# A change to a kernel

A Trainium2 kernel in raw Bass. Each change is traced through the code before it is run; then its result is given, and at the end why.

## The kernel

This version passes the check below. Parts that the changes do not touch are left out, as marked.

~~~python
from contextlib import ExitStack
import numpy as np
import concourse.bass as bass
from concourse import mybir
ALU = mybir.AluOpType
ACT = mybir.ActivationFunctionType
AX = mybir.AxisListType.X
F32 = mybir.dt.float32
F32R = mybir.dt.float32r
F16 = mybir.dt.float16
BF16 = mybir.dt.bfloat16
U32 = mybir.dt.uint32
I32 = mybir.dt.int32
P = 128
# ... lines 15 to 17 left out
        for _ in range(steps):
# ... lines 19 to 33 left out
def adaln_two_layer_kernel(nc, query, Wq0, bq0, Wk0, bk0, Wv0, bv0, Wo0, bo0, conv_w, conv_b, W_fc, W_proj, c0, wmod0,
                           Wq1, bq1, Wk1, bk1, Wv1, bv1, Wu1, bu1, Wo1, bo1, scale1, Wg, W1, W2, W3, c1, wmod1, out):
    B, S, E = query.shape
    H0, _, KS = conv_w.shape
    D0 = E // H0
    H1, D1 = 8, E // 8
    F = W_fc.shape[0]
    NX, _, HID = W1.shape
    T = S // P
    C = E // P
    FC = F // P
    HC = HID // P
    G = 2
    TG = T // G
    N = S // G
    TILES = H0 * T
    NK = H0 - 1
    NMOD = 6 * E
# ... lines 52 to 75 left out
    with ExitStack() as ctx:
        def sb(name, shape, dt=F32):
            return ctx.enter_context(nc.sbuf_tensor(name, shape, dt))
        def sem(name):
            return ctx.enter_context(nc.semaphore(name))
        ident = sb("ident", [P, P])
# ... lines 82 to 92 left out
        WfcT = sb("WfcT", [P, C, F])
        WprojT = sb("WprojT", [P, FC, E])
        Wg_sb = sb("Wg_sb", [P, C, NX])
        bq_col = sb("bq_col", [P, C])
        bk_col = sb("bk_col", [P, C])
        bv_row = sb("bv_row", [P, E])
        bo0_row = sb("bo0_row", [P, E])
        bqkvu_row = sb("bqkvu_row", [P, 4 * E])
        bo1_row = sb("bo1_row", [P, E])
        scale_row = sb("scale_row", [P, E])
        filt = sb("filt", [P, C, H0, KS])
        filt_h = [sb(f"filt_h{i}", [P, C, KS]) for i in range(2)]
        convb_row = sb("convb_row", [P, H0])
        siluT = sb("siluT", [P, 2, C, B])
        X = sb("X", [P, T, E])
# ... lines 108 to 118 stand in the diff
        rstd = sb("rstd", [P, T])
        V_head = [sb(f"V_head{i}", [P, T, VW], BF16) for i in range(2)]
        exp_bias = sb("exp_bias", [P, 2])
        neg_max = sb("neg_max", [P, 2])
        row_inv = sb("row_inv", [P, T, H0])
        KV = [sb(f"KV{i}", [P, C, P]) for i in range(2)]
        kv_new = sb("kv_new", [P, C, P])
        V_rest = kv_new[:, 0, :].rearrange("p (t d) -> p t d", d=D0)
# ... lines 127 to 133 left out
        before = sb("before", [P, P], BF16)
# ... lines 135 to 142 left out
        KB = 256
# ... lines 144 to 146 left out
        arena = sb("arena", [P, 64 * KB])
        def at(kib, *shape, space=work):
            n = int(np.prod(shape))
            flat = space[:, int(kib * KB):int(kib * KB) + n]
            if len(shape) == 1:
                return flat
            if len(shape) == 2:
                return flat.rearrange("p (a b) -> p a b", b=shape[1])
            if len(shape) == 3:
                return flat.rearrange("p (a b c) -> p a b c", b=shape[1], c=shape[2])
# ... lines 157 to 168 stand in the diff
        P_both = [p.bitcast(F16) for p in P_buf]
        PT_both = [at(48 + 4 * i, S, space=arena).bitcast(F16).rearrange("p (t q) -> p t q", q=P) for i in range(RINGP)]
        P_hi = [p[:, 0:2 * KB].bitcast(F16) for p in P_buf]
        P_lo = [p[:, 2 * KB:4 * KB].bitcast(F16) for p in P_buf]
        PT_buf = [at(48 + 4 * i, S, space=arena) for i in range(RINGP)]
# ... lines 174 to 179 left out
        Q_hi = at(0, C, S, space=split)
        Q_lo = at(8, C, S, space=split)
        Kt_hi = [at(16 + 8 * i, C, S, space=split) for i in range(2)]
        Kt_lo = [at(32 + 8 * i, C, S, space=split) for i in range(2)]
        Kt = [Hn[:, :, :].rearrange("p (c a) e -> p c (a e)", c=C), hT[:, :, :]]
        hid = at(0, FC, GT)
# ... lines 186 to 237 left out
        XF = [Hn[:, :, :], hT[:, :, :].rearrange("p c (a e) -> p (c a) e", e=E), at(44, T, E), X[:, :, :]]
        gb_rows = MOD[:, 0, 0:B, :]
        score_c = ctx.enter_context(nc.psum_tensor("score_c", [P, 1024], F32))
        pv_banks = [ctx.enter_context(nc.psum_tensor(f"pv_bank{i}", [P, 512], F32)) for i in range(2)]
        bank = [score_c[:, 0:512], score_c[:, 512:1024], pv_banks[0][:, :], pv_banks[1][:, :]]
        score_a = ctx.enter_context(nc.psum_tensor("score_a", [P, 1024], F32))
        score_b = ctx.enter_context(nc.psum_tensor("score_b", [P, 1024], F32))
        scores = [score_a, score_b, score_c]
        wide = [score_a[:, 0:512], score_a[:, 512:1024], score_b[:, 0:512], score_b[:, 512:1024]]
        first_ps = [bank[0], bank[1], wide[0], wide[1]]
        qkv_ps = [bank[0], bank[1]] + wide
        pv_tiles = [b.rearrange("p (k n) -> p k n", n=64)[:, 0:2, 0:VW] for b in bank[2:4]]
        s_ident = sem("s_ident")
# ... lines 251 to 256 stand in the diff
        s_silu_ps = sem("s_silu_ps")
        s_silu_sb = sem("s_silu_sb")
        s_modps = sem("s_modps")
        s_modcp = sem("s_modcp")
        s_modrow = sem("s_modrow")
        s_modst = sem("s_modst")
        s_const = sem("s_const")
        s_moda = sem("s_moda")
# ... lines 265 to 267 left out
        s_h0 = sem("s_h0")
        s_hT0_ps = sem("s_hT0_ps")
        s_hT0 = sem("s_hT0")
        s_x = sem("s_x")
# ... lines 272 to 282 left out
        s_vhead = sem("s_vhead")
# ... lines 284 to 356 left out
        s_yo = sem("s_yo")
        s_ys = [sem(f"s_ys{s}") for s in range(2)]
# ... lines 359 to 365 stand in the diff
                          (Wo1, WoT1, None)]
        wt_banks = []
        for i, (_, dst, slot) in enumerate(square_weights):
            blocks = [stage_sq[i][:, oc, ic * P:(ic + 1) * P] for ic in range(C) for oc in range(C)]
            wt_banks.append((blocks, dst[:, :, :] if slot is None else dst[:, :, slot * E:(slot + 1) * E]))
        for ic in range(C):
            for half in range(2):
                blocks = [stage_fc[:, 4 * half + k, ic * P:(ic + 1) * P] for k in range(4)]
                wt_banks.append((blocks, WfcT[:, ic:ic + 1, half * 512:(half + 1) * 512]))
        for pair in range(FC // 2):
            blocks = [stage_proj[:, oc, f * P:(f + 1) * P] for f in (2 * pair, 2 * pair + 1) for oc in range(C)]
            wt_banks.append((blocks, WprojT[:, 2 * pair:2 * pair + 2, :]))
        x_dram = query.rearrange("b (t p) e -> b p t e", p=P)
# ... lines 379 to 381 left out
        def group_rows(dram, n):
            return dram[n // G, :, n % G * TG:(n % G + 1) * TG, :]
        a_dram = heads_dram.rearrange("b (t p) e -> b p t e", p=P)
        res_dram = resid_dram.rearrange("b (t p) e -> b p t e", p=P)
# ... lines 386 to 393 stand in the diff
            def load_batch(b, g):
                tiles = slice(g * TG, (g + 1) * TG)
                sp.dma_start(X[:, tiles, :], x_dram[b, :, tiles, :]).then_inc(s_x, 16)
            def load_mod(b):
                for l in range(2):
                    sp.dma_start(MODV[b % 2][:, l, :, :], mod_rows_dram[l, b, :].rearrange(
                        "(m e) -> m e", e=E).partition_broadcast(P)).then_inc(s_md[b % 2], 16)
            def transpose_probs(t):
# ... lines 402 to 404 left out
                    sp.wait_ge(s_pv, t - RINGP + 1)
                sp.dma_start_transpose(PT_both[r], P_both[r]).then_inc(s_pt[r], 16)
# ... lines 407 to 413 stand in the diff
                    transpose_probs(t)
                sp.wait_ge(s_att, (b + 1) * T)
# ... lines 416 to 418 left out
            def load_rows(n):
                sp.dma_start(XB[n % 4], group_rows(x_dram, n)).then_inc(s_xb[n % 4], 16)
            def middle(n):
# ... lines 422 to 425 left out
                if 0 <= done < NG:
                    sp.wait_ge(s_h[3], done + 1)
                    sp.dma_start(group_rows(res_dram, done), XB[done % 4]).then_inc(s_xres, 16)
                    if done % 2 == 1 and done // G + 2 < B:
                        load_mod(done // G + 2)
# ... lines 431 to 460 left out
                block_out_weights(k, s, e, wait)
            sp.wait_ge(s_modrow, 1)
# ... lines 463 to 472 stand in the diff
            for b in range(B):
                attention_batch(b)
            sp.wait_ge(s_h0, 2 * (B + 1))
# ... lines 476 to 492 left out
            for b in range(B):
                sp.dma_start(gb_rows[:, b, :],
                             mod_rows_dram[1, b, 5 * E:6 * E].partition_broadcast(P)).then_inc(s_fin_in, 16)
# ... lines 496 to 503 left out
            for b in range(B):
                for g in range(G):
                    tiles = slice(g * TG, (g + 1) * TG)
                    sp.wait_ge(s_fin, b * T + (g + 1) * TG)
                    sp.dma_start(out_dram[b, :, tiles, :], XF[b][:, tiles, :]).then_inc(s_out, 16)
# ... lines 509 to 518 stand in the diff
            nc.gpsimd.drain()
            nc.gpsimd.affine_select(out=ident[:, :], in_=ident[:, :], compare_op=ALU.not_equal, fill=1.0, base=0,
                                    pattern=[[-1, P]], channel_multiplier=1)
            nc.gpsimd.affine_select(out=causal[:, :], in_=causal[:, :], compare_op=ALU.is_ge, fill=0.0, base=0,
# ... lines 523 to 527 left out
            nc.gpsimd.memset(every[:, :], 1.0)
            nc.gpsimd.tensor_tensor(before[:, :], causal[:, :], ident[:, :], ALU.subtract)
            nc.gpsimd.drain()
# ... lines 531 to 536 stand in the diff
                for c in range(C):
                    pool.wait_ge(s_ktap, b * (NK * C) + (h - 1) * C + c + 1)
                    tick(0)
                    for t in (2, 1):
# ... lines 541 to 546 left out
                        last = nc.gpsimd.tensor_tensor(Kt[i][:, c, :], Kt[i][:, c, :],
                                                       tap_mid if t == 1 and c == 0 else tap, ALU.add)
# ... lines 549 to 551 left out
            def split_keys(b, h, i):
                for c in range(C):
                    pool.wait_ge(s_kt_hi, b * (H0 * C) + h * C + c + 1)
                    nc.gpsimd.tensor_tensor(Kt_lo[i][:, c, :], Kt[i][:, c, :], Kt_hi[i][:, c, :].bitcast(F32),
                                            ALU.subtract).then_inc(s_kt_lo, 1)
            def split_v(b, h, i):
# ... lines 558 to 564 left out
                nc.gpsimd.tensor_tensor(part[2], V_rest, part[1], ALU.subtract).then_inc(s_vhead, 1)
# ... lines 566 to 586 left out
            for n in range(NG + 2):
                if n < NG:
                    for j in range(TG):
                        pool.wait_ge(s_p1sb, n * 2 * TG + 2 * j + 2)
                        nc.gpsimd.tensor_tensor(T1[:, j, :], T1[:, j, :], bqkvu_row[:, :], ALU.add).then_inc(s_t1, 1)
# ... lines 592 to 638 left out
        def _(pe):
            mm = nc.tensor.matmul
            pe.wait_ge(s_ident, 1)
            pe.wait_ge(s_silu_c, 1)
            for l in range(2):
                for c in range(C):
                    k = l * C + c
# ... lines 646 to 652 stand in the diff
                    pe.wait_ge(s_modcp, 3)
                for n in range(3):
                    for c in range(C):
                        last = mm(wide[n + 1][0:B, :], siluT[:, l, c, :],
# ... lines 657 to 668 stand in the diff
                    for j in range(TG):
                        last = nc.tensor.transpose(first_ps[2 * g + c][:, j * P:(j + 1) * P],
                                                   h0[:, g * TG + j, c * P:(c + 1) * P], ident[:, :])
                    last.then_inc(s_hT0_ps, 1)
            def project_qkv(b, units):
                for u in units:
# ... lines 675 to 678 left out
                    dst = qkv_ps[u % 6]
                    if u < 8:
                        w, oc, g = (WkT0, WqT0)[u // 4], u % 2, (u % 4) // 2
                        for c in range(C):
                            last = mm(dst, w[:, c, oc * P:(oc + 1) * P], hT[:, c, g * N:(g + 1) * N],
                                      start=(c == 0), stop=(c == C - 1))
                    else:
                        for k in range(2):
                            j = 2 * (u - 8) + k
                            for c in range(C):
                                last = mm(dst[:, k * E:(k + 1) * E], hT[:, c, j * P:(j + 1) * P], WvT0[:, c, :],
                                          start=(c == 0), stop=(c == C - 1))
                    last.then_inc(s_qkv_ps, 1)
            def score_tile(b, h, hs, qt):
                i, lt = hs % 2, hs * T + qt
                if qt == 0:
                    pe.wait_ge(s_kt_lo, b * (H0 * C) + h * C + C)
# ... lines 696 to 705 left out
            def times_v(b, h, hs, qt):
                i, lt, r = hs % 2, hs * T + qt, qt % RINGP
                t = b * TILES + h * T + qt
                if qt == 0:
                    pe.wait_ge(s_vhead, b * H0 + h + 1)
# ... lines 711 to 753 left out
            def heads_out(n):
                pe.wait_ge(s_al[n % 2], 16 * (n // 2 + 1))
                if n >= 2:
                    pe.wait_ge(s_at[1], (n - 1) * TG)
                    pe.wait_ge(s_kv, kv_count((n - 1) * TG - 1 - n % G))
# ... lines 759 to 762 left out
            def ffn_in(n):
                pe.wait_ge(s_hT[1], n * C + C)
                for f in range(FC):
# ... lines 766 to 770 left out
                    else:
                        pe.wait_ge(s_relu, n * FC + f - 3)
# ... lines 773 to 776 left out
            def ffn_out(n):
                pe.wait_ge(s_hid, (n + 1) * FC)
# ... lines 779 to 795 left out
            def linear_a(n, j):
# ... lines 797 to 800 left out
                elif n + 1 < NG:
                    pe.wait_ge(s_relu, (n + 2) * FC)
# ... lines 803 to 878 left out
            def ranks(b):
                pe.wait_ge(s_onehot, b + 1)
                pe.wait_ge(s_spk, min(2 * (b * G + 4), 2 * NG))
# ... lines 882 to 977 left out
            with pe.Fori(0, B) as b:
# ... lines 979 to 988 left out
                for h in range(H0 - 2, H0):
                    attention_head(b, h, h)
                project_qkv(b + 1, range(4))
                for qt in range(T - LAG, T):
                    times_v(b, H0 - 1, H0 - 1, qt)
# ... lines 994 to 996 left out
            experts()
        @block.scalar
# ... lines 999 to 1027 stand in the diff
                nc.scalar.drain()
                nc.scalar.activation(std[:, 0:TG], ln_var[:, 0:TG], ACT.Exp, scale=-0.5).then_inc(s_std[k], 1)
            def features(n, k, dst):
                for c in range(C):
                    act.wait_ge(s_hT_ps[k], n * C + c + 1)
                    copy(dst[:, c, :], bank[c][:, :]).then_inc(s_hT[k], 1)
# ... lines 1034 to 1038 left out
            def first_features(seen, g):
                for c in range(C):
                    act.wait_ge(s_hT0_ps, seen + g * C + c + 1)
                    copy(hT[:, c, g * N:(g + 1) * N], first_ps[2 * g + c]).then_inc(s_hT0, 1)
            def keys_hi(b, h, i, c):
                copy(Kt_hi[i][:, c, :], Kt[i][:, c, :]).then_inc(s_kt_hi, 1)
            def filter_head(h, i):
                copy(filt_h[i][:, :, :], filt[:, :, bass.ds(h, 1), :].rearrange("p c h t -> p c (h t)"))
            def first_tap(h, i, c):
                nc.scalar.activation(Kt[i][:, c, :], K_raw[:, c, 0:S], ACT.Copy,
                                     scale=filt[:, c, bass.ds(h, 1), 0]).then_inc(s_ktap, 1)
            def middle_tap(h):
                nc.scalar.activation(tap_mid, K_raw[:, 0, 1:1 + S], ACT.Copy,
                                     scale=filt[:, 0, bass.ds(h, 1), 1]).then_inc(s_mid, 1)
# ... lines 1053 to 1083 left out
            def project_out(n, layer):
                for j in range(TG):
# ... lines 1086 to 1088 left out
                    copy(AT[layer][j % 2].rearrange("p a b -> p (a b)"), bank[j % 2][:, 0:E]).then_inc(s_at[layer], 1)
            def ffn_in(n):
                for f in range(FC + 1):
                    k = n * FC + f
                    if f < FC:
# ... lines 1094 to 1096 left out
                        nc.scalar.activation(relu[f % 2], wide[(f + 2) % 4], ACT.Relu).then_inc(s_relu, 1)
# ... lines 1098 to 1104 left out
            def project1(n):
                for u in range(2 * TG):
# ... lines 1107 to 1111 left out
                    copy(T1[:, j, half * 512:(half + 1) * 512], bank[u % 2][:, :]).then_inc(s_p1sb, 1)
# ... lines 1113 to 1121 left out
            def silus(n, j):
                nc.scalar.activation(T1[:, j, 2 * E:4 * E], T1[:, j, 2 * E:4 * E], ACT.Silu).then_inc(s_silu1, 1)
            def copy_qk(n, j):
# ... lines 1125 to 1129 left out
                copy(kT[t % 3].rearrange("p a b -> p (a b)"), wide[t % 2][:, E:2 * E]).then_inc(s_qkT, 1)
# ... lines 1131 to 1149 left out
            def logits(n):
                features(n, 3, hT3)
                act.wait_ge(s_logit, n + 1)
                copy(gate[0][:, n % G * TG:(n % G + 1) * TG, :],
                     bank[2][:, 0:TG * NX].rearrange("p (t x) -> p t x", x=NX)).then_inc(s_logit_sb, 1)
            def middle(n):
# ... lines 1156 to 1182 left out
                if n >= 2 and n % 2 == 1:
                    act.wait_ge(s_gap, (n - 2) // G + 1)
                    nc.scalar.activation(top[:, 3, :], top[:, 2, :], ACT.Exp).then_inc(s_gexp, 1)
            def rows_hi(k, s):
                act.wait_ge(s_xt, k + 1)
                copy(x_hi[s].rearrange("p c n -> p (c n)"), bank[0][:, :]).then_inc(s_x_hi, 1)
            def weights_hi(s, i, seen):
                act.wait_ge(s_w12[s], seen)
                copy(W12_hi[s][:, C * i:C * i + C, :], W12s[s][:, C * i:C * i + C, :]).then_inc(s_w12_hi, 1)
            def out_weights_hi(s, seen):
                act.wait_ge(s_w3[s], seen)
                copy(W3_hi[s], W3s[s]).then_inc(s_w3_hi, 1)
            def hidden(k, hc, between, reused):
                n = HC * k + hc
                act.wait_ge(s_hx, n + 1)
                nc.scalar.activation(silu[hc % 2], wide[hc][:, 0:BLK], ACT.Silu).then_inc(s_silux, 1)
# ... lines 1199 to 1202 left out
                copy(G_hi[hc], wide[hc][:, 0:BLK]).then_inc(s_g_hi, 1)
# ... lines 1204 to 1226 left out
            def weigh_first(n):
                act.wait_ge(s_yg[n % RING], 16 * TOP * (n // RING + 1))
                if n >= 2:
# ... lines 1230 to 1237 stand in the diff
                for u in range(8):
                    oc, g = u % 2, (u % 4) // 2
                    act.wait_ge(s_qkv_ps, b * 12 + u + 1)
                    if u < 4:
                        dst, bias = K_raw[:, oc, 1 + g * N:1 + (g + 1) * N], bk_col
                    else:
                        dst, bias = QT[:, oc, g * N:(g + 1) * N], bq_col
                    nc.scalar.activation(dst, qkv_ps[u % 6], ACT.Identity, bias=bias[:, oc:oc + 1]).then_inc(s_qk_act, 1)
                nc.scalar.drain()
                for c in range(C):
                    copy(Q_hi[:, c, :], QT[:, c, :]).then_inc(s_q_hi, 1)
# ... lines 1249 to 1263 left out
                for h in range(H0 - 2, H0):
# ... lines 1265 to 1271 left out
        def _(dve):
            V_ = nc.vector
            for k in range(NBK):
                V_.memset(count[:, k:k + 1], float(k))
            for x in range(NX):
                V_.memset(region[:, x:x + 1], float(x * REGION))
                V_.memset(free_row[:, x:x + 1], float(x * REGION))
            V_.memset(blockdiag[:, :], 0.0)
            for x in range(NX):
                V_.memset(rank_bonus[:, x:x + 1], float(NX - x))
# ... lines 1282 to 1309 stand in the diff
                sq = square_y[:, 0:n]
                V_.scalar_tensor_tensor(out=sq, in0=guess, scalar=-0.5, in1=guess, op0=ALU.mult, op1=ALU.mult)
                V_.drain()
                V_.scalar_tensor_tensor(out=sq, in0=v, scalar=eps, in1=sq, op0=ALU.add, op1=ALU.mult)
                V_.drain()
                V_.scalar_tensor_tensor(out=root, in0=sq, scalar=1.5, in1=guess, op0=ALU.add, op1=ALU.mult)
                V_.drain()
            def norm(n, k, dst):
                l, m, mod, x = k // 2, 3 * (k % 2), MODV[n // G % 2], XB[n % 4]
# ... lines 1319 to 1328 left out
                if k == 3 and n >= 4:
                    dve.wait_ge(s_scat, TOP * T * 16 * (n // G - 1))
                for j in range(TG):
                    V_.scalar_tensor_tensor(out=dst[:, j, :], in0=x[:, j, :], scalar=mv[:, j, 0:1],
# ... lines 1333 to 1335 left out
                for j in range(TG):
                    last = V_.scalar_tensor_tensor(out=dst[:, j, :], in0=dst[:, j, :], scalar=rstd[:, j:j + 1],
                                                   in1=mod[:, l, m, :], op0=ALU.mult, op1=ALU.add)
                last.then_inc(s_h[k], 1)
                V_.drain()
            def first_centre(b, j):
                return V_.scalar_tensor_tensor(out=h0[:, j, :], in0=X[:, j, :], scalar=mv[:, j, 0:1],
                                               in1=MODA[:, bass.ds(b, 1), 1, :].rearrange("p a e -> p (a e)"),
                                               op0=ALU.subtract, op1=ALU.mult)
            def first_scale(b, j):
                return V_.scalar_tensor_tensor(out=h0[:, j, :], in0=h0[:, j, :], scalar=rstd[:, j:j + 1],
                                               in1=MODA[:, bass.ds(b, 1), 0, :].rearrange("p a e -> p (a e)"),
# ... lines 1348 to 1354 stand in the diff
                V_.drain()
# ... lines 1356 to 1364 stand in the diff
                    last = first_scale(0, j)
                    if j % TG == TG - 1:
                        last.then_inc(s_h0, 1)
            def convolve_first_head(b):
                dve.wait_ge(s_qk_act, b * 8 + 4)
                for c in range(C):
                    V_.tensor_scalar(Kt[0][:, c, :], K_raw[:, c, 0:S], filt[:, c, 0, 0:1], None, ALU.mult)
                for t in (1, 2):
                    V_.drain()
                    for c in range(C):
                        last = V_.scalar_tensor_tensor(out=Kt[0][:, c, :], in0=K_raw[:, c, t:t + S],
                                                       scalar=filt[:, c, 0, t:t + 1], in1=Kt[0][:, c, :],
                                                       op0=ALU.mult, op1=ALU.add)
                        if t == 2:
                            last.then_inc(s_k0, 1)
            def largest(b, h, hs, qt):
# ... lines 1381 to 1384 left out
                V_.scalar_tensor_tensor(out=exp_bias[:, i:i + 1], in0=neg_max[:, i:i + 1],
                                        scalar=convb_row[:, bass.ds(h, 1)], in1=convb_row[:, bass.ds(h, 1)],
                                        op0=ALU.subtract, op1=ALU.add).then_inc(s_max, 1)
# ... lines 1388 to 1394 left out
            def sums(b, h, qt, whole):
                dve.wait_ge(s_pv, b * TILES + h * T + qt + 2)
                pv = pv_tiles[qt // 2 % 2]
                V_.reduce_sum(A[:, qt:qt + 2, bass.ds(h * D0, D0)],
                              pv[:, :, 1:VW].rearrange("p k (v d) -> p k d v", v=VP), AX)
                V_.reciprocal(row_inv[:, qt:qt + 2, bass.ds(h, 1)], pv[:, :, 0:1]).then_inc(s_sums, 1)
                if whole:
                    V_.drain()
                    for k in range(qt, qt + 2):
                        heads = A[:, k, :].rearrange("p (h d) -> p h d", d=D0)
                        V_.tensor_tensor(heads, heads, row_inv[:, k, :].unsqueeze(2).to_broadcast([P, H0, D0]),
# ... lines 1406 to 1412 stand in the diff
                elif qt < 6:
                    if qt == 2:
# ... lines 1415 to 1418 left out
                    if qt % 2 == 1:
                        last.then_inc(s_h0, 1)
            def attention_head(b, h, hs):
                next_stats, last_head = hs == H0 - 2, hs == H0 - 1
                for qt in range(T):
                    if next_stats:
                        if qt == 0:
                            dve.wait_ge(s_x, b * 32 + 64)
                        V_.bn_stats(stats[:, qt, :], X[:, qt, :])
# ... lines 1428 to 1445 left out
            def project_out(n, layer, dsts, bias):
                for i in range(2):
                    part = XB[n % 4][:, 2 * i:2 * i + 2, :]
                    dve.wait_ge(s_op[layer], n * TG + 2 * i + 2)
                    V_.tensor_tensor(prod, dsts[i].rearrange("p (k e) -> p k e", k=2),
                                     bias[:, :].unsqueeze(1).to_broadcast([P, 2, E]),
                                     ALU.add).then_inc(s_op_used[layer], 1)
# ... lines 1453 to 1457 left out
            def heads_out(n):
                dve.wait_ge(s_xb[n % 4], 16 * (n // 4 + 1))
                dve.wait_ge(s_md[n // G % 2], 32 * (n // G // 2 + 1))
# ... lines 1461 to 1487 left out
            def activate1(n):
# ... lines 1489 to 1492 left out
                for j in range(TG):
                    V_.scalar_tensor_tensor(out=T1[:, j, 0:2 * E], in0=T1[:, j, 0:2 * E], scalar=0.0, in1=EX[:, j, :],
                                            op0=ALU.max, op1=ALU.add).then_inc(s_elu, 1)
# ... lines 1496 to 1507 left out
            def sum_key_values(n, j):
# ... lines 1509 to 1518 left out
                if t % T >= 1:
                    V_.tensor_tensor(kv_new[:, :, :], ps, diag, ALU.mult)
                    V_.drain()
                    V_.tensor_tensor(KV[(t + 1) % 2][:, :, :], KV[t % 2][:, :, :], kv_new[:, :, :],
                                     ALU.add).then_inc(s_kv, 1)
                else:
                    V_.tensor_tensor(KV[(t + 1) % 2][:, :, :], ps, diag, ALU.mult).then_inc(s_kv, 1)
                V_.drain()
            def mask(n, j):
                t = n * TG + j
                for c in range(C):
# ... lines 1530 to 1532 left out
                    V_.tensor_tensor(EM[:, c, :, :], bank[2 + c][:, :].rearrange("p (h n) -> p h n", h=4),
                                     causal[:, :].unsqueeze(1).to_broadcast([P, 4, P]), ALU.mult).then_inc(s_em, 1)
# ... lines 1535 to 1558 left out
            def choose(b):
# ... lines 1560 to 1573 left out
                dve.wait_ge(s_logit_sb, G * (b + 1))
# ... lines 1575 to 1584 left out
                V_.tensor_tensor(chosen[:, :, :], one1, one2, ALU.add).then_inc(s_onehot, 1)
# ... lines 1586 to 1674 left out
            def hidden(k, hc, between=None):
# ... lines 1676 to 1682 left out
                V_.tensor_tensor(G_lo[hc], wide[hc][:, 0:BLK], G_hi[hc].bitcast(F32), ALU.subtract).then_inc(s_g, 1)
            def keep_rows(k, s, stored):
# ... lines 1685 to 1687 left out
                V_.tensor_copy(yrow[s].rearrange("p t e -> p (t e)"), bank[2 + s][:, :]).then_inc(s_yo, 1)
# ... lines 1689 to 1710 left out
            def combine(n):
# ... lines 1712 to 1714 left out
                V_.scalar_tensor_tensor(out=y, in0=y, scalar=weight_all[:, b, T + j:T + j + 1], in1=weighed[n % 2],
                                        op0=ALU.mult, op1=ALU.add)
                V_.drain()
                V_.tensor_tensor(y, y, gb_rows[:, b, :], ALU.mult)
# ... lines 1719 to 1724 stand in the diff
                        V_.memset(K_raw[:, i, edge:edge + 1], 0.0)
                V_.drain()
                convolve_first_head(b)
                for c in range(C):
                    dve.wait_ge(s_q_hi, b * C + c + 1)
                    V_.tensor_tensor(Q_lo[:, c, :], QT[:, c, :], Q_hi[:, c, :].bitcast(F32),
                                     ALU.subtract).then_inc(s_q_lo, 1)
                for c in range(C):
# ... lines 1733 to 1738 stand in the diff
                    V_.tensor_tensor(V[:, j:j + 2, :], qkv_ps[u % 6].rearrange("p (k e) -> p k e", k=2),
                                     bv_row[:, :].unsqueeze(1).to_broadcast([P, 2, E]), ALU.add).then_inc(s_v, 1)
# ... lines 1741 to 1748 left out
                for h in range(H0 - 2, H0):
# ... lines 1750 to 1775 left out
    for i, (shape, dtype) in enumerate(_OUTS):
# ... lines 1777 to 1782 left out
~~~

## The check

Each version is built for the chip and then run in the instruction-level simulator with its race detector on. The run must end, and the outputs must be finite and agree with the reference within bounds. A version can fail by a data race, a semaphore race, a deadlock, NaN or inf, wrong values, a read of memory that it has not written, or a refusal by the build. The simulator fills memory that was never written with NaN and refuses most reads of bytes that still belong to an earlier tile.

## Change 1, to the kernel above

~~~diff
--- before.py
+++ after.py
@@ -108,11 +108,6 @@
         MOD = sb("MOD", [P, 2, 6, E])
         Hn = sb("Hn", [P, T, E])
         hT = sb("hT", [P, C, S])
-        c_rows = X[0:B, 0:2, :]
-        silu_rows = X[0:B, 2:4, :]
-        mod_rows = MOD[0:B, :, :, :].rearrange("b l m e -> b l (m e)")
-        mod_tmp = Hn[0:B, 0:4, :].rearrange("b (l i) e -> b l i e", l=2)
-        mod_tmp2 = Hn[0:B, 4:8, :].rearrange("b (l i) e -> b l i e", l=2)
         stats = sb("stats", [P, T, 6])
         mv = sb("mv", [P, T, 2])
         std = sb("std", [P, T])
@@ -157,12 +152,18 @@
             raise ValueError(shape)
         MODA = MOD[:, :, :, :].rearrange("p l m e -> p (l m) e")[:, 0:2 * (B + 1), :].rearrange(
             "p (b m) e -> p b m e", m=2)
-        h0 = at(8, T, E)
+        h0 = X
+        mod_rows = at(8, 2, NMOD)[0:B]
+        mod_tmp = at(32, 2, 2, E)[0:B]
+        mod_tmp2 = at(36, 2, 2, E)[0:B]
         levels = spike_levels(STEPS, BETA, THRESHOLD)
-        stage_sq = [at(2 * i, C, E) for i in range(9)]
-        stage_fc = at(18, FC, E)
-        stage_proj = hT[:, :, :]
-        stage_mod = [at(26 + 12 * l, C, NMOD) for l in range(2)]
+        stage_sq = [at(2 * i, C, E, space=arena) for i in range(9)]
+        stage_fc = at(18, FC, E, space=arena)
+        stage_proj = at(26, C, F, space=arena)
+        stage_mod = [at(34 + 12 * l, C, NMOD, space=arena) for l in range(2)]
+        c_rows = at(58, 2, E, space=arena)[0:B]
+        silu_rows = at(60, 2, E, space=arena)[0:B]
+        silu_wide = KV[1]
         QT = at(0, C, S)
         V = at(8, T, E)
         P_buf = [at(k, S) for k in (0, 4, 16, 20)]
@@ -251,6 +252,12 @@
         s_load = sem("s_load")
         s_table = sem("s_table")
         s_loadm = sem("s_loadm")
+        s_loadc = sem("s_loadc")
+        s_load_first = sem("s_load_first")
+        s_load_qkv = sem("s_load_qkv")
+        s_silu_wide = sem("s_silu_wide")
+        s_first_ps = sem("s_first_ps")
+        s_first_shift = sem("s_first_shift")
         s_wt_ps = sem("s_wt_ps")
         s_wt_sb = sem("s_wt_sb")
         s_silu_c = sem("s_silu_c")
@@ -359,7 +366,7 @@
         s_yg = [sem(f"s_yg{i}") for i in range(RING)]
         s_half = sem("s_half")
         s_fin = sem("s_fin")
-        NLOAD = 9 + 2 + 1
+        NLOAD = 6 + 2 + 1
         NTABLE = 2 + 8 + 1 + H0
         square_weights = [(Wq0, WqT0, None), (Wk0, WkT0, None), (Wv0, WvT0, None), (Wo0, WoT0, None),
                           (Wq1, WqkvuT1, 0), (Wk1, WqkvuT1, 1), (Wv1, WqkvuT1, 2), (Wu1, WqkvuT1, 3),
@@ -386,8 +393,19 @@
         block = ctx.enter_context(nc.Block())
         @block.sync
         def _(sp):
+            mod_src = [w.rearrange("(c p) n -> p c n", p=P) for w in (wmod0, wmod1)]
+            for l, c in enumerate((c0, c1)):
+                sp.dma_start(c_rows[:, l, :], c).then_inc(s_loadc, 16)
+            sp.dma_start(stage_mod[0][:, :, 0:2 * E], mod_src[0][:, :, 0:2 * E]).then_inc(s_load_first, 16)
+            for g in range(G):
+                sp.dma_start(X[:, g * TG:(g + 1) * TG, :],
+                             x_dram[0, :, g * TG:(g + 1) * TG, :]).then_inc(s_x, 16)
             for i, (w, _, _) in enumerate(square_weights):
-                sp.dma_start(stage_sq[i], w.rearrange("(o p) i -> p o i", p=P)).then_inc(s_load, 16)
+                sp.dma_start(stage_sq[i], w.rearrange("(o p) i -> p o i", p=P)
+                             ).then_inc(s_load_qkv if i < 3 else s_load, 16)
+                if i == 2:
+                    sp.dma_start(stage_mod[0][:, :, 2 * E:NMOD], mod_src[0][:, :, 2 * E:NMOD]).then_inc(s_loadm, 16)
+                    sp.dma_start(stage_mod[1], mod_src[1]).then_inc(s_loadm, 16)
             sp.dma_start(stage_fc, W_fc.rearrange("(o p) i -> p o i", p=P)).then_inc(s_load, 16)
             sp.dma_start(stage_proj, W_proj.rearrange("(o p) i -> p o i", p=P)).then_inc(s_load, 16)
             sp.dma_start(Wg_sb[:, :, :], Wg.rearrange("(c p) x -> p c x", p=P)).then_inc(s_load, 16)
@@ -407,7 +425,7 @@
                 if t < BLANKS:
                     sp.dma_start(routed_dram[t * P:(t + 1) * P, :], blank).then_inc(s_blank, 16)
             def attention_batch(b):
-                sp.wait_ge(s_h0, 2 * (b + 1))
+                sp.wait_ge(s_hT0_ps, (b + 1) * G * C)
                 for g in range(G):
                     load_batch((b + 1) % B, g)
                 for t in range(b * TILES, (b + 1) * TILES):
@@ -463,10 +481,7 @@
             for l in range(2):
                 sp.dma_start(mod_rows_dram[l], mod_rows[:, l, :]).then_inc(s_modst, 16)
             sp.wait_ge(s_modst, 32)
-            sp.wait_ge(s_wt_sb, len(wt_banks))
-            for g in range(G):
-                load_batch(0, g)
-            for b in range(B + 1):
+            for b in range(1, B + 1):
                 sp.dma_start(MODA[:, b, :, :].rearrange("p m e -> p (m e)"),
                              mod_rows_dram[0, b % B, 0:2 * E].partition_broadcast(P)).then_inc(s_moda, 16)
             sp.wait_ge(s_ident, 1)
@@ -509,10 +524,6 @@
             sp.wait_ge(s_out, B * G * 16)
         @block.gpsimd
         def _(pool):
-            pool.dma_start(c_rows[:, 0, :], c0).then_inc(s_loadm, 16)
-            pool.dma_start(c_rows[:, 1, :], c1).then_inc(s_loadm, 16)
-            pool.dma_start(stage_mod[0], wmod0.rearrange("(c p) n -> p c n", p=P)).then_inc(s_loadm, 16)
-            pool.dma_start(stage_mod[1], wmod1.rearrange("(c p) n -> p c n", p=P)).then_inc(s_loadm, 16)
             nc.gpsimd.memset(ident[:, :], 0.0)
             nc.gpsimd.memset(causal[:, :], 1.0)
             nc.gpsimd.memset(blank, 0.0)
@@ -531,6 +542,17 @@
             for i in range(2):
                 nc.gpsimd.memset(V_head[i][:, :, 0:1], 1.0)
             nc.gpsimd.drain()
+            pool.dma_start(bq_col[:, :], bq0.rearrange("(c p) -> p c", p=P), allow_slow_non_contiguous=True).then_inc(s_table, 16)
+            pool.dma_start(bk_col[:, :], bk0.rearrange("(c p) -> p c", p=P), allow_slow_non_contiguous=True).then_inc(s_table, 16)
+            for dst, src in ((bv_row[:, :], bv0), (bo0_row[:, :], bo0), (bo1_row[:, :], bo1), (scale_row[:, :], scale1),
+                             (bqkvu_row[:, 0:E], bq1), (bqkvu_row[:, E:2 * E], bk1),
+                             (bqkvu_row[:, 2 * E:3 * E], bv1), (bqkvu_row[:, 3 * E:4 * E], bu1)):
+                pool.dma_start(dst, src.partition_broadcast(P)).then_inc(s_table, 16)
+            pool.dma_start(convb_row[:, :], conv_b.partition_broadcast(P)).then_inc(s_table, 16)
+            for i in range(H0):
+                rows = slice(D0 * (i % 8), D0 * (i % 8) + D0)
+                pool.dma_start(filt[rows, i // 8, :, :],
+                             conv_w[:, i, :].partition_broadcast(D0)).then_inc(s_table, 16)
             def tick(m):
                 return nc.gpsimd.tensor_tensor(pool_tick[:, m:m + 1], ident[:, 0:1], ident[:, 0:1], ALU.mult)
             def convolve_keys(b, h, i):
@@ -646,7 +668,21 @@
                     last = nc.tensor.transpose(wide[0][:, k * B:(k + 1) * B], silu_rows[:, l, c * P:(c + 1) * P],
                                                ident[0:B, 0:B])
             last.then_inc(s_silu_ps, 1)
-            pe.wait_ge(s_loadm, 64)
+            pe.wait_ge(s_silu_wide, 1)
+            pe.wait_ge(s_load_first, 16)
+            for c in range(C):
+                last = mm(wide[0], silu_wide[:, c, :], stage_mod[0][:, c, 0:2 * E], start=(c == 0), stop=(c == C - 1))
+            last.then_inc(s_first_ps, 1)
+            def transpose_weights(banks):
+                for i in banks:
+                    if i >= 4:
+                        pe.wait_ge(s_wt_sb, i - 3)
+                    for k, blk in enumerate(wt_banks[i][0]):
+                        last = nc.tensor.transpose(bank[i % 4][:, k * P:(k + 1) * P], blk, ident[:, :])
+                    last.then_inc(s_wt_ps, 1)
+            pe.wait_ge(s_load_qkv, 48)
+            transpose_weights(range(3))
+            pe.wait_ge(s_loadm, 32)
             pe.wait_ge(s_silu_sb, 1)
             for l in range(2):
                 if l == 1:
@@ -657,12 +693,8 @@
                                   stage_mod[l][:, c, n * 512:(n + 1) * 512], start=(c == 0), stop=(c == C - 1))
                     last.then_inc(s_modps, 1)
             pe.wait_ge(s_load, 16 * NLOAD)
-            for i, (blocks, _) in enumerate(wt_banks):
-                if i >= 4:
-                    pe.wait_ge(s_wt_sb, i - 3)
-                for k, blk in enumerate(blocks):
-                    last = nc.tensor.transpose(bank[i % 4][:, k * P:(k + 1) * P], blk, ident[:, :])
-                last.then_inc(s_wt_ps, 1)
+            transpose_weights(range(3, len(wt_banks)))
+            pe.wait_ge(s_wt_sb, len(wt_banks))
             def transpose_first(seen, g):
                 pe.wait_ge(s_h0, seen + g + 1)
                 for c in range(C):
@@ -999,29 +1031,21 @@
         def _(act):
             def copy(dst, src):
                 return nc.scalar.activation(dst, src, ACT.Copy)
-            act.dma_start(bq_col[:, :], bq0.rearrange("(c p) -> p c", p=P), allow_slow_non_contiguous=True).then_inc(s_table, 16)
-            act.dma_start(bk_col[:, :], bk0.rearrange("(c p) -> p c", p=P), allow_slow_non_contiguous=True).then_inc(s_table, 16)
-            for dst, src in ((bv_row[:, :], bv0), (bo0_row[:, :], bo0), (bo1_row[:, :], bo1), (scale_row[:, :], scale1),
-                             (bqkvu_row[:, 0:E], bq1), (bqkvu_row[:, E:2 * E], bk1),
-                             (bqkvu_row[:, 2 * E:3 * E], bv1), (bqkvu_row[:, 3 * E:4 * E], bu1)):
-                act.dma_start(dst, src.partition_broadcast(P)).then_inc(s_table, 16)
-            act.dma_start(convb_row[:, :], conv_b.partition_broadcast(P)).then_inc(s_table, 16)
-            for i in range(H0):
-                rows = slice(D0 * (i % 8), D0 * (i % 8) + D0)
-                act.dma_start(filt[rows, i // 8, :, :],
-                             conv_w[:, i, :].partition_broadcast(D0)).then_inc(s_table, 16)
-            act.wait_ge(s_loadm, 64)
+            nc.scalar.preload_act_table(ACT.Silu)
+            act.wait_ge(s_loadc, 32)
             nc.scalar.activation(silu_rows, c_rows, ACT.Silu).then_inc(s_silu_c, 1)
+            nc.scalar.preload_act_table_set("natural_log_exp_and_others")
             act.wait_ge(s_silu_ps, 1)
             copy(siluT[:, :, :, :].rearrange("p l c b -> p (l c b)"), wide[0][:, 0:2 * C * B]).then_inc(s_silu_sb, 1)
-            for l in range(2):
-                for n in range(3):
-                    act.wait_ge(s_modps, 3 * l + n + 1)
-                    copy(mod_rows[:, l, n * 512:(n + 1) * 512], wide[n + 1][0:B, :]).then_inc(s_modcp, 1)
-            for i, (_, dst) in enumerate(wt_banks):
-                act.wait_ge(s_wt_ps, i + 1)
-                copy(dst, bank[i % 4][:, :].rearrange("p (a b) -> p a b", a=dst.shape[1])).then_inc(s_wt_sb, 1)
-            act.wait_ge(s_table, 16 * NTABLE)
+            act.wait_ge(s_silu_sb, 1)
+            copy(silu_wide[:, :, :], siluT[:, 0, :, 0:1].to_broadcast([P, C, P])).then_inc(s_silu_wide, 1)
+            act.wait_ge(s_first_ps, 1)
+            copy(MODA[:, 0, 0, :], wide[0][:, 0:E]).then_inc(s_first_shift, 1)
+            def keep_weights(banks):
+                for i in banks:
+                    out_w = wt_banks[i][1]
+                    act.wait_ge(s_wt_ps, i + 1)
+                    copy(out_w, bank[i % 4][:, :].rearrange("p (a b) -> p a b", a=out_w.shape[1])).then_inc(s_wt_sb, 1)
             def roots(n, k):
                 act.wait_ge(s_var[k], n + 1)
                 nc.scalar.activation(ln_var[:, 0:TG], mv[:, 0:TG, 1], ACT.Ln, bias=eps_ln[:, 0:1])
@@ -1230,8 +1254,14 @@
                     act.wait_ge(s_fin, n - 1)
                 nc.scalar.activation(weighed[n % 2], Yg[:, TOP * (n % RING), :], ACT.Copy,
                                      scale=weight_all[:, n // T, n % T:n % T + 1]).then_inc(s_half, 1)
-            nc.scalar.preload_act_table_set("natural_log_exp_and_others")
+            keep_weights(range(3))
             first_roots(1)
+            for l in range(2):
+                for n in range(3):
+                    act.wait_ge(s_modps, 3 * l + n + 1)
+                    copy(mod_rows[:, l, n * 512:(n + 1) * 512], wide[n + 1][0:B, :]).then_inc(s_modcp, 1)
+            keep_weights(range(3, len(wt_banks)))
+            act.wait_ge(s_table, 16 * NTABLE)
             for g in range(G):
                 first_features(0, g)
             with act.Fori(0, B) as b:
@@ -1282,28 +1312,6 @@
             V_.drain()
             for h in range(4):
                 V_.memset(blockdiag[32 * h:32 * h + 32, 32 * h:32 * h + 32], 1.0)
-            dve.wait_ge(s_table, 16 * NTABLE)
-            isd = float(1.0 / np.sqrt(D0))
-            V_.tensor_scalar(filt[:, :, :, :], filt[:, :, :, :], isd, None, ALU.mult)
-            V_.drain()
-            dve.wait_ge(s_modcp, 6)
-            m6 = mod_rows[:, :, :].rearrange("b l (m e) -> b l m e", e=E)
-            for m in (1, 4):
-                V_.tensor_scalar(m6[:, :, m, :], m6[:, :, m, :], 1.0, None, ALU.add)
-            for i, m in enumerate((2, 5)):
-                V_.tensor_scalar(mod_tmp[:, :, i, :], m6[:, :, m, :], -1.0, None, ALU.mult)
-                V_.tensor_scalar(mod_tmp2[:, :, i, :], m6[:, :, m, :], 0.0, 2.0, ALU.is_ge, ALU.mult)
-            V_.drain()
-            for i, m in enumerate((2, 5)):
-                V_.tensor_tensor(mod_tmp[:, :, i, :], mod_tmp[:, :, i, :], m6[:, :, m, :], ALU.max)
-            V_.tensor_scalar(mod_tmp2[:, :, :, :], mod_tmp2[:, :, :, :], -1.0, None, ALU.add)
-            V_.drain()
-            V_.tensor_scalar(mod_tmp[:, :, :, :], mod_tmp[:, :, :, :], 0.25, None, ALU.max)
-            V_.drain()
-            for i, m in enumerate((2, 5)):
-                V_.tensor_tensor(m6[:, :, m, :], mod_tmp[:, :, i, :], mod_tmp2[:, :, i, :], ALU.mult)
-            V_.drain()
-            V_.memset(mod_tmp[:, 0, 0, 0:1], 0.0).then_inc(s_modrow, 1)
             def row(b, l, m, n):
                 return MODV[b % 2][:, l, m:m + 1, :].to_broadcast([P, n, E])
             def sharpen(v, eps, guess, root, n):
@@ -1348,7 +1356,6 @@
                                                op0=ALU.mult, op1=ALU.add)
             def first_norm():
                 dve.wait_ge(s_x, 32)
-                dve.wait_ge(s_moda, 16 * (B + 1))
                 V_.memset(neg_max[:, :], 0.0).then_inc(s_afree, 16)
                 for j in range(T):
                     V_.bn_stats(stats[:, j, :], X[:, j, :])
@@ -1356,9 +1363,13 @@
                 for j in range(T):
                     last = V_.bn_aggr(mv[:, j, :], stats[:, j, :])
                 last.then_inc(s_var0, 1)
+                dve.wait_ge(s_first_ps, 1)
+                V_.tensor_scalar(MODA[:, 0, 1, :], wide[0][:, E:2 * E], 1.0, None, ALU.add)
                 V_.drain()
                 for j in range(T):
                     first_centre(0, j)
+                V_.drain()
+                dve.wait_ge(s_first_shift, 1)
                 dve.wait_ge(s_std0, 1)
                 sharpen(mv[:, :, 1], 1e-5, std[:, :], rstd[:, :], T)
                 for j in range(T):
@@ -1406,7 +1417,7 @@
                                          ALU.mult).then_inc(s_att, 1)
             def next_norm(b, qt):
                 if qt == 0:
-                    dve.wait_ge(s_vhead, b * H0 + H0)
+                    dve.wait_ge(s_moda, 16 * B)
                 if qt < 2:
                     for j in range(TG * qt, TG * qt + TG):
                         first_centre(b + 1, j)
@@ -1719,6 +1730,28 @@
                 V_.drain()
                 V_.tensor_tensor(XF[b][:, j, :], XF[b][:, j, :], y, ALU.add).then_inc(s_fin, 1)
             first_norm()
+            dve.wait_ge(s_table, 16 * NTABLE)
+            isd = float(1.0 / np.sqrt(D0))
+            V_.tensor_scalar(filt[:, :, :, :], filt[:, :, :, :], isd, None, ALU.mult)
+            V_.drain()
+            dve.wait_ge(s_modcp, 6)
+            m6 = mod_rows[:, :, :].rearrange("b l (m e) -> b l m e", e=E)
+            for m in (1, 4):
+                V_.tensor_scalar(m6[:, :, m, :], m6[:, :, m, :], 1.0, None, ALU.add)
+            for i, m in enumerate((2, 5)):
+                V_.tensor_scalar(mod_tmp[:, :, i, :], m6[:, :, m, :], -1.0, None, ALU.mult)
+                V_.tensor_scalar(mod_tmp2[:, :, i, :], m6[:, :, m, :], 0.0, 2.0, ALU.is_ge, ALU.mult)
+            V_.drain()
+            for i, m in enumerate((2, 5)):
+                V_.tensor_tensor(mod_tmp[:, :, i, :], mod_tmp[:, :, i, :], m6[:, :, m, :], ALU.max)
+            V_.tensor_scalar(mod_tmp2[:, :, :, :], mod_tmp2[:, :, :, :], -1.0, None, ALU.add)
+            V_.drain()
+            V_.tensor_scalar(mod_tmp[:, :, :, :], mod_tmp[:, :, :, :], 0.25, None, ALU.max)
+            V_.drain()
+            for i, m in enumerate((2, 5)):
+                V_.tensor_tensor(m6[:, :, m, :], mod_tmp[:, :, i, :], mod_tmp2[:, :, i, :], ALU.mult)
+            V_.drain()
+            V_.memset(mod_tmp[:, 0, 0, 0:1], 0.0).then_inc(s_modrow, 1)
             with dve.Fori(0, B) as b:
                 for i in range(C):
                     for edge in (0, S + 1):
@@ -1733,6 +1766,7 @@
                     dve.wait_ge(s_kt_hi, b * (H0 * C) + c + 1)
                     V_.tensor_tensor(Kt_lo[0][:, c, :], Kt[0][:, c, :], Kt_hi[0][:, c, :].bitcast(F32),
                                      ALU.subtract).then_inc(s_kt_lo, 1)
+                dve.wait_ge(s_modst, 32)
                 for u in range(8, 12):
                     j = 2 * (u - 8)
                     dve.wait_ge(s_qkv_ps, b * 12 + u + 1)
~~~

### Trace

1. Hunks in order.
- 108: `c_rows`, `silu_rows`, `mod_rows`, `mod_tmp`, `mod_tmp2` leave X, MOD and Hn.
- 157: `h0` becomes X. `mod_rows` and the temporaries go to `work`, and the stages and c/silu rows to `arena`. `silu_wide` is KV[1].
- 251: six semaphores are added.
- 359: NLOAD goes from 12 to 9.
- 386: SP issues c, the first mod columns, X, and the weights.
- 407: the `attention_batch` wait moves from `s_h0` to `s_hT0_ps`.
- 463: the load of batch 0 leaves, and MODA rows 1..B are loaded.
- 509 and 531: Pool loses the mod DMAs and gains the tables.
- 646 and 657: PE gains an early product into `wide[0]`, and the weight transposes split 3 plus the rest.
- 999 and 1230: ACT is reordered.
- 1282, 1348, 1356: the mod arithmetic moves behind `first_norm`, which now makes the scale of MODA row 0.
- 1406: `next_norm` waits on `s_moda`.
- 1719 and 1733: the moved block, and a wait `s_modst, 32`.

2. Extents. XF lists four batches, so B=4; E=256, C=2, S=F=1024, T=8, TG=4 and NMOD=1536 fit the shapes. In arena, `stage_sq` fills KiB 0..18, fc 18..26, proj (2*1024 floats) 26..34, mod 34..46 and 46..58, c 58..60, silu 60..62. All of it is disjoint and under 64. In work, `mod_rows` takes 3072 floats, 8..20, and the temporaries take 32..36 and 36..40. Work reaches at least 52 through `at(44, T, E)`. The shape (C, F) matches W_proj rearranged by output block.

3. Load counts. Squares 3..8 give six, and fc, proj and Wg three: 144 = 16*NLOAD. `s_load_qkv` gets 3*16=48, `s_loadm` 2*16=32, `s_loadc` 32, `s_load_first` 16. Each wait asks for the full total, so partial completions of DMAs sharing a semaphore cannot pass it. `s_x` reaches 32 from the two early halves, and batch 0's later prefetch makes 64, which is `b * 32 + 64`. The table DMAs are the same list on Pool, 2+8+1+H0.

4. Does the chain before the first norm close in a circle? ACT does silu, then PE transposes, ACT copies `siluT` and `silu_wide`, PE multiplies and increments `s_first_ps`. ACT copies the shift, keeps banks 0..2, then `first_roots` needs `s_var0`. DVE increments `s_var0` before waiting for `s_first_ps`. PE meanwhile transposes three weights and starts the mod products. At l=1 it waits for `s_modcp` 3, which ACT supplies after the roots. DVE takes `s_modcp` 6 only after `first_norm`. No circle appears.

5. Values of MODA row 0. `silu_wide[:, c, :]` repeats column b=0 over 128 outputs, so the [128,512] product has batch 0's shift and scale in every partition. ACT keeps 0:E. DVE adds 1 to E:2E, as the later block does for m=1. `first_centre` uses index 1 after a drain, and `first_scale` uses index 0 after `s_first_shift`. The operands are SBUF fp32 and one 2 KiB bank, both legal.

6. Bank reuse. `silu_ps` output in `wide[0]` is read by ACT before `silu_wide` is made. The mod products use wide[1..3]. The next printed write of `wide[0]` is `transpose_first` behind `s_h0`, which follows both readers. Weight bank i%4 waits for `s_wt_sb` i-3: i=3 needs none, i=4 needs 1, and the final wait takes them all. Since ACT does `modcp` before `keep_weights(3..)`, that final wait also frees wide[1].

7. Are the two readers of `wide[0]` apart? ACT waits for `s_first_ps` then copies 0:E, while DVE waits for the same count then reads E:2E. Nothing orders these reads, and they share a bank and all quadrants. The Trainium skill, PSUM page, counts ScalarE-read with VectorE-read as a collision even at disjoint columns. There is no data conflict between bytes. In time, DVE first needs both X halves, queued behind the mod columns, then eight `bn_stats`, a drain and eight `bn_aggr`. ACT is probably already done, yet PE's fp32 products could end late enough to release both together. This stays open as a possible B.

8. X as h0. Centre and scale in place are elementwise and come after `bn_stats` and a drain. Who overwrites X? `attention_batch(0)` waits for `s_hT0_ps` 4, all transposes of batch 0; b=1 waits for 8; b=3 for 16. Those counts cover DVE too, as transposes follow `s_h0`. The kept wait `s_h0, 2 * (B + 1)` does not cover the transposes of the extra batch. However, SP has already waited for `s_att` B*T, which needs the last `times_v`. PE runs `project_qkv(b + 1, range(4))`, hence those transposes, before it, and matmuls complete in program order. The suspicion ends there.

9. The removed `s_vhead` wait protected V at work 8..16 from h0, and h0 no longer lies there. `s_moda` totals 16*B from rows 1..B, exactly the new wait. These DMAs precede `attention_batch`, so SP does not block itself. MODA rows in MOD no longer alias `mod_rows`.

10. V and `mod_rows` overlap at 8..16, and P_buf[2] at 16..20. DVE waits for `s_modst` 32 before the first V write. Exponentials depend on DVE's later `s_max`, so they are ordered too. QT at 0..8 is clear. Q_hi and the other split buffers are written behind `s_qkv_ps`, after PE's stage reads. Where `split` lives is left out.

11. filt scaling now follows `s_h0`, so that semaphore no longer orders ACT's reads. `first_tap` reads K_raw column 0, which DVE zeroes inside the loop. A version free of races must wait for a DVE increment after that memset, hence after scaling. `filter_head` and `middle_tap` lack that argument, and their calls are left out. DVE's own `convolve_first_head` follows the scaling.

12. `mod_tmp` and `mod_tmp2` at work 32..40 are now written while ACT may write `K_raw`. K_raw's address and that of `tap_mid` are left out, so this cannot be settled either way. ACT's table preload of Silu precedes the silu; the second set serves Ln and Exp, and Copy is in every set.

13. KV[1]'s first printed later write is `sum_key_values`, far after PE has read `silu_wide`. Pool's DMAs touch no memset buffer printed; `s_table` guards ACT and DVE before their uses.

14. Weighing: no certain fault is found. The remaining risks are the paired reads of `wide[0]`, the filt reads and the hidden K_raw placement, all of which would show as a race. The riskiest new access is X overwritten by the prefetch, closed by `sp.wait_ge(s_hT0_ps, (b + 1) * G * C)`. The forecast is a pass, with B the likeliest alternative.

Verdict before the run: it passes the check (chance of passing: 66 in 100).

### Result

The version failed with a data race.

~~~text
PsumBankConflict: PSUM bank conflict (core 0): DVE READ(score_a) and the earlier Activation READ(score_a) both use PSUM bank 4, partitions 0-31, and nothing orders them: the earlier instruction is Activation instruction #4 and engine DVE is only synchronized with Activation instructions through #3.
Prior Instruction I-9345 : ACT Activation wait:S[s_first_ps]>=1 out=[dt.float32@MOD_set:[[3072, 128], [1, 256]]] in=[dt.float32@score_a_set:[[1024, 128], [1, 256]], 0, 1, 0] func=ActivationFunctionType.Copy  update:S[s_first_shift]++1
Current Instruction I-12129 : DVE TensorScalarPtr wait:S[s_first_ps]>=1 out=[dt.float32@MOD_set+256:[[3072, 128], [1, 256]]] in=[dt.float32@score_a_set+256:[[1024, 128], [1, 256]], 1] op0=AluOpType.add reverse0=False op1=AluOpType.bypass reverse1=False apply_transpose=False is_tensor_scalar_addr=False is_scalar_tensor_tensor=False is_tensor_tensor_scan=False negate_second_output=False 
~~~

## Trying a fix

Step 7 found this. DVE I-12129 reads score_a columns 256:512 and Activation I-9345 reads 0:256, both in bank 4 after `s_first_ps` 1. DVE must wait for `s_first_shift` before its read; ACT increments it without needing DVE, so the existing wait can move up.

~~~diff
--- before.py
+++ after.py
@@ -1365,4 +1365,5 @@
                 last.then_inc(s_var0, 1)
                 dve.wait_ge(s_first_ps, 1)
+                dve.wait_ge(s_first_shift, 1)
                 V_.tensor_scalar(MODA[:, 0, 1, :], wide[0][:, E:2 * E], 1.0, None, ALU.add)
                 V_.drain()
@@ -1370,5 +1371,4 @@
                     first_centre(0, j)
                 V_.drain()
-                dve.wait_ge(s_first_shift, 1)
                 dve.wait_ge(s_std0, 1)
                 sharpen(mv[:, :, 1], 1e-5, std[:, :], rstd[:, :], T)
~~~

ACT's copy now completes before DVE opens the same bank, and the later read of the shift row stays covered. No circle arises: `s_var0` is incremented earlier, and ACT reaches the copy before `first_roots`. No count or space total changes. The remaining risk is a second race that this one hid, in the filt reads or in the unseen placement of `K_raw` beside `mod_tmp`; a pass is more likely. Chance of passing: 77 in 100.

The patched version passed the check.

The run confirms that the moved wait removes the reported conflict and that no other one showed; the patched version was not run on a chip. The patch cures the fault. The kept `dve.wait_ge(s_first_ps, 1)` is redundant, since ACT's copy waited for the same count. The patch rules out the overlap of the two reads, and `first_centre` now also follows ACT's copy.

## Why change 1 failed

The deciding rule, from the Trainium skill's PSUM page, goes by bank and 32-partition quadrant: two engines may not access one together, reads against reads and disjoint columns included. Before the change, only ACT read the modulation products out of PSUM; DVE took them from `mod_rows` in SBUF behind `dve.wait_ge(s_modcp, 6)`, so no second reader met ACT on those banks.

A chip would be harmed if the reads overlapped: the PSUM page measures status 1004 and wrong data for ScalarE-read with VectorE-read on one bank and quadrant. Whether they overlap in this kernel was not run.

The trace in hindsight. Step 7 found the exact pair and the rule, then went wrong in weighing it: "ACT is probably already done" and "This stays open as a possible B". It assumed that likely timing could stand in for an order. No printed DVE wait before the read depends on the ACT copy; `s_first_shift` is waited for only later, and `s_x` comes from DMAs. The missing order was therefore certain from the printed lines, whatever the schedule, and a race detector judges order. Step 14's "no certain fault is found" contradicts step 7's own "Nothing orders these reads".

Step 2 deduces four batches from `XF` having four entries; that gives room for at most four, and B is not printed. Nothing in the verdict hangs on it, and the PSUM arithmetic does not use B.

Steps 11 and 12 named possible races on `filt` and around `mod_tmp` with `K_raw`. The patched version keeps those lines unchanged, and the check reported nothing there. The placements and calls remain unprinted, so what orders them is not shown.

To carry over. When two of TensorE, ScalarE and VectorE access the same PSUM bank and quadrant, as here where one semaphore increment releases both, look for a chain of waits that orders one access after the other, even where both only read disjoint columns. An expectation that one engine finishes sooner does not close the question.
